# A change to a kernel

A Trainium2 kernel in raw Bass. Each change is traced through the code before it is run; then its result is given, and at the end why.

## The inputs

The reference program's inputs, by name, type and shape:

~~~text
x: float32 [128, 32, 512]
cond_512: float32 [128, 64]
L0_cond_weights: float32 [4, 32, 32, 3]
L0_cond_biases: float32 [4, 32]
L0_cond_mod_w: float32 [4, 32, 64]
L0_cond_mod_b: float32 [4, 32]
L0_ffn_w_gate_up: float32 [2752, 512]
L0_ffn_w_down: float32 [512, 1376]
L1_cond_weights: float32 [4, 32, 32, 3]
L1_cond_biases: float32 [4, 32]
L1_cond_mod_w: float32 [4, 32, 64]
L1_cond_mod_b: float32 [4, 32]
L1_ffn_up: float32 [16, 32, 128]
L1_ffn_down: float32 [16, 128, 32]
L1_ffn_perm: int32 [512]
~~~

## The kernel

This version passes the check below. Parts that the changes do not touch are left out, as marked.

~~~python
from contextlib import ExitStack
import numpy as np
import concourse.bass as bass
from concourse import mybir
F32 = mybir.dt.float32
F32R = mybir.dt.float32r
I32 = mybir.dt.int32
ALU = mybir.AluOpType
ACT = mybir.ActivationFunctionType
BATCH, CH, LEN = 128, 32, 512
P = 128
J = 4
NBLK = LEN // J
STYLE = 64
KT = 3
LAYERS = 4
SCALE = float(1.0 / np.sqrt(CH * KT ** 2))
EPS = 1e-8
BLUR = [0.125, 0.375, 0.375, 0.125]
TB = 16
TOK = TB * CH
TURNS = BATCH // TB
GB = 4
GROUPS = BATCH // GB
SUBS = TB // GB
HB = TB // 2
HN = HB * CH
INNER = NBLK - 2
TQ, TL, TU = 5, 7, 9
WINDOWS = 3 * J
FF = 1376
FCH = [(c, min(P, FF - c)) for c in range(0, FF, P)]
NF = len(FCH)
HEADS, HM = 16, 128
HPQ = P // CH
SEG = 3
NX, N1, NY, NZ, NV, NVB = 12, 10, 17, 14, 12, 9
A0, A1, A2, A3, D3, D1, S2, S3 = range(8)
NTAB = 8
def compose_coefficients():
    kb = np.convolve(np.array(BLUR), np.array(BLUR)) * 2.0
    c = np.zeros((TQ, KT, TL), np.float32)
    for q in range(TQ):
        for k in range(KT):
            for la in range(TL):
                at = 2 * (la - 3) + 4 + k - q
                if 0 <= at < len(kb):
                    c[q, k, la] = kb[at]
    return c
class Sems:
    def __init__(self, ctx, nc, L):
        def sem(name):
            return ctx.enter_context(nc.semaphore(f"{name}_{L}"))
# ... lines 54 to 62 left out
        self.piece_in = [sem(f"piece_in{i}") for i in range(4)]
        self.piece_hi = sem("piece_hi")
# ... lines 65 to 69 left out
        self.out_done = [sem(f"out_done{s}") for s in range(SUBS)]
# ... lines 71 to 90 left out
            self.up_high = sem("up_high")
# ... lines 92 to 100 left out
E_DMAS = J * J
STEPS = 6
STEP_SQ, STEP_SUMS, STEP_TAB, STEP_A4 = 11, 12, 25, 26
STEP_LIFT = 36
STEP_STYLED = 47
# ... lines 106 to 111 left out
        self.before = vec_before
# ... lines 113 to 126 left out
def build(nc, d, out):
    x1_dram = nc.dram_tensor("x1_scratch", [BATCH, CH, J, NBLK], F32, kind="Internal").ap()
    x_of = [d["x0"], x1_dram]
    y_of = [x1_dram, out]
    a4_dram = [nc.dram_tensor(f"a4_rows_{L}", [BATCH, CH], F32, kind="Internal").ap() for L in range(2)]
    edge_dram = [nc.dram_tensor(f"edge_rows_{L}", [2 * SEG, J, GROUPS, GB, CH], F32, kind="Internal").ap()
                 for L in range(2)]
    MM = nc.tensor.matmul
    V = nc.vector
    with ExitStack() as top:
        def sb(name, shape, dt=F32, c=top):
            return c.enter_context(nc.sbuf_tensor(name, shape, dt))
        bank = [top.enter_context(nc.psum_tensor(f"bank{i}", [P, 512], F32)) for i in range(8)]
        sems = [Sems(top, nc, L) for L in range(2)]
        zeroed = top.enter_context(nc.semaphore("zeroed"))
        pick_in = top.enter_context(nc.semaphore("pick_in"))
        zeros_ready = top.enter_context(nc.semaphore("zeros_ready"))
        pick_ready = top.enter_context(nc.semaphore("pick_ready"))
# ... lines 145 to 181 left out
        def by_layer(v):
            return v.rearrange("p (l n) -> p l n", l=LAYERS)
# ... lines 184 to 190 left out
        class Link:
            def __init__(self, eng, vec):
                self.eng, self.vec, self.done = eng, vec, 0
            def __call__(self, ins):
                self.done += 1
                ins.then_inc(self.vec, 1)
                self.eng.wait_ge(self.vec, self.done)
            def at(self, step):
                assert self.done == step, (self.done, step)
        def load_styles(sp, L):
            S = sems[L]
            for dst, src in ((cond, d["cond"]), (modw, d["modw"][L]), (wio, d["wio"][L]),
                             (modb[:], d["modb"][L])):
                sp.dma_start(dst, src).then_inc(S.style_in, 16)
        def load_lifts(sp, L):
            S = sems[L]
            for dst, src in ((w2r[:], d["w2r"][L]), (coef[:], d["coef"]), (w4[:], d["w4"][L]),
                             (bias[:], d["bias"][L]), (ident[:], d["ident"]), (lift1, d["lift1"][L]),
                             (lift3a[:], d["lift3a"][L]), (lift3b[:], d["lift3b"][L])):
                sp.dma_start(dst, src).then_inc(S.lift_in, 16)
        N_STYLE, N_LIFT = 4, 8
        def load_a4(q, L, t):
            q.dma_start(a4[:], a4_dram[L].rearrange("b o -> (b o)")[bass.ds(t * TOK, TOK)]
                        .partition_broadcast(KT * CH)).then_inc(sems[L].a4_in, 16)
        def spread(sp, L, hh):
            for g in range(J):
                tiles = 3 if g == 0 else 2
                for j in range(J):
                    sp.dma_start(taps_e[CH * j:CH * (j + 1), g + j:g + j + J * (tiles - 1) + 1:J,
                                        hh * HN:(hh + 1) * HN],
                                 h3[CH * g:CH * (g + 1), 0:tiles, :]).then_inc(sems[L].e_in[hh], 16)
        def style_products(pe, L, b):
            pe.wait_ge(sems[L].style_in, 16 * N_STYLE)
            for l in range(LAYERS):
                last = MM(b[:, l * BATCH:(l + 1) * BATCH], modw[:, l, :], cond, start=True, stop=True)
            last.then_inc(sems[L].prods, 1)
        def style_sums(pe, L, b):
            pe.wait_ge(sems[L].vec, STEP_SQ)
            for l in range(LAYERS):
                last = MM(b[:, l * BATCH:(l + 1) * BATCH], wsq[:, l, :, :].rearrange("p r o -> p (r o)"),
                          sq[:, l, :], start=True, stop=True)
            last.then_inc(sems[L].prods, 1)
        def style_flip(pe, L, b):
            pe.wait_ge(sems[L].vec, STEP_TAB)
            pe.wait_ge(sems[L].lift_in, 16 * N_LIFT)
            nc.tensor.transpose(b[:, 0:CH], tab2[0:CH, 0, :], ident[0:CH, 0:CH]).then_inc(sems[L].prods, 1)
        def style_root(act, L):
            act.wait_ge(sems[L].vec, STEP_SUMS)
            nc.scalar.activation(dj, va, ACT.Sqrt).then_inc(sems[L].roots, 1)
        def style_factors_1(dve, L, link, b):
            S = sems[L]
# ... lines 242 to 254 left out
        def style_factors_2(dve, L, link, b):
            S = sems[L]
# ... lines 257 to 270 left out
        def style_factors_3(dve, L, link, b):
            S = sems[L]
# ... lines 273 to 287 left out
        def style_factors_4(dve, L, link):
            for r in range(GB):
                q = slice(CH * r, CH * (r + 1))
                link(V.tensor_copy(tg[q, 0:D3, :], tab[q, :, r::GB]))
                link(V.tensor_copy(tg[q, D3:NTAB, :], tab2[q, :, r::GB]))
            for n, f in enumerate((D1, S2, S3)):
                link(V.tensor_scalar(bt[:, n, :], tg[:, f, :], bias[:, n:n + 1], None, ALU.mult))
        def step(pe, L, t, n, banks):
            S = sems[L]
            a, b = banks
            hh, st = divmod(n, 3)
            if n > 0:
                pe.wait_ge(S.kept, STEPS * t + n)
            if st == 0:
                pe.wait_ge(S.seed, 4 * t + 2 * (hh + 1))
                MM(a[:, 0:HN], lift1[:, 0:P], r0, start=True, stop=True)
                last = MM(a[0:CH, HN:2 * HN], lift1[:, P:P + CH], r0, start=True, stop=True)
            if st == 1:
                la, lb = (x.rearrange("p a b -> p (a b)") for x in (lift2a[:], lift2b))
                for c0, at in ((0, 0), (3 * CH, HN)):
                    MM(a[:, at:at + HN], la[:, c0:c0 + P], h1a[:], start=True, stop=False)
                    last = MM(a[:, at:at + HN], lb[:, c0:c0 + P], h1b, start=False, stop=True)
            if st == 2:
                MM(a[:, 0:HN], lift3b[:, 0:P], h2b[:], start=True, stop=True)
                MM(a[:, HN:2 * HN], lift3a[:, 0:P], h2a[:], start=True, stop=False)
                MM(a[:, HN:2 * HN], lift3b[:, P:2 * P], h2b[:], start=False, stop=True)
                last = MM(b[0:CH, 0:HN], lift3a[:, P:P + CH], h2a[:], start=True, stop=True)
            last.then_inc(S.lifted, 1)
        def first_matrix(dve, L, t, hh):
            S = sems[L]
            f = tab[0:KT * CH, A3, bass.ds(t * TB + hh * HB, HB)].unsqueeze(2).to_broadcast([KT * CH, HB, CH])
            w = w4[:].unsqueeze(1).to_broadcast([KT * CH, HB, CH])
            V.tensor_tensor(r0.rearrange("p (b o) -> p b o", b=HB), w, f, ALU.mult).then_inc(S.seed, 1)
            dve.wait_ge(S.a4_in, 16 * t + 16)
            dve.wait_ge(S.seed, 4 * t + 2 * hh + 1)
            V.tensor_tensor(r0, r0, a4[:, hh * HN:(hh + 1) * HN], ALU.mult).then_inc(S.seed, 1)
        def keep(dve, L, t, n, banks):
            S = sems[L]
            a, b = banks
            hh, st = divmod(n, 3)
            dve.wait_ge(S.lifted, STEPS * t + n + 1)
            if st == 2 and not (isinstance(t, int) and t == 0 and hh == 0):
                dve.wait_ge(S.e_in[1 - hh], 16 * E_DMAS * t + 16 * E_DMAS * hh)
            tiles = {0: ((h1a[:], a, 0, P), (h1b, a, HN, CH)),
                     1: ((h2a[:], a, 0, P), (h2b[:], a, HN, P)),
                     2: ((h3[:, 0, :], a, 0, P), (h3[:, 1, :], a, HN, P), (h3[0:CH, 2, :], b, 0, CH))}[st]
            for dst, src, at, m in tiles:
                f = tab[0:m, (A2, A1, A0)[st], bass.ds(t * TB + hh * HB, HB)].unsqueeze(2).to_broadcast([m, HB, CH])
                last = V.tensor_tensor(dst.rearrange("p (b o) -> p b o", b=HB),
                                       src[0:m, at:at + HN].rearrange("p (b o) -> p b o", b=HB), f, ALU.mult)
            last.then_inc(S.kept, 1)
            if n == 0:
                first_matrix(dve, L, t, 1)
        def net_tiles(steps, one, two, ta, bd, e, banks, net_in):
            G = steps.groups
            wide = G * SEG
            def view(t, n):
                return t[:, 0:wide * n].rearrange("p (g s n) -> p g s n", g=G, s=SEG)
            return {"nx": view(one, NX), "n1": view(two, N1), "ny": view(one, NY), "nz": view(two, NZ),
                    "nv": view(one, NV), "nvb": view(two, NVB), "ta": ta, "view": view,
                    "no": ta[:, 0:SEG * G * J].rearrange("p (s j g) -> p s g j", s=SEG, j=J),
                    "bd": bd.rearrange("p (l n) -> p l n", n=P),
                    "e": e.rearrange("p (r s n) -> p r s n", r=2, s=SEG),
                    "steps": steps, "banks": banks, "net_in": net_in}
        def net_products(pe, L, T, stage):
            S = sems[L]
            bd, at = T["bd"], T["steps"]
            G = at.groups
            banks = T["banks"][stage]
            def taps(dst, l, ks, moving):
                for n, (k, src) in enumerate(zip(ks, moving)):
                    last = MM(dst, bd[:, l * KT + k, :], src, start=(n == 0), stop=(n == len(ks) - 1))
                last.then_inc(S.net, 1)
            def win(t, g0, gn, a, n):
                return T[t][:, g0:g0 + gn, :, a:a + n].rearrange("p g s n -> p (g s) n")
            def cols(b, gn, n):
                return b[:, 0:gn * SEG * n].rearrange("p (g n) -> p g n", n=n)
# ... lines 365 to 388 left out
        def net_values(dve, L, T, link, stage):
            S = sems[L]
            at = T["steps"]
            G = at.groups
            own = slice(at.g0, at.g0 + G)
            banks = T["banks"].get(stage)
            def evacuate(b, dst, g0, gn, n, fa_, fb_):
                src = b[:, 0:gn * SEG * n].rearrange("p (g s n) -> p g s n", g=gn, s=SEG)
                g = slice(at.g0 + g0, at.g0 + g0 + gn)
                x = tg[:, fa_, g].unsqueeze(2).unsqueeze(3).to_broadcast([P, gn, SEG, n])
                y = bt[:, fb_, g].unsqueeze(2).unsqueeze(3).to_broadcast([P, gn, SEG, n])
                link(V.tensor_tensor(dst, src, x, ALU.mult))
                link(V.tensor_tensor(dst, dst, y, ALU.add))
            def blur(dst, src, n, gain):
                w = [src[:, :, :, t:t + n].rearrange("p g s n -> p (g s) n") for t in range(4)]
                o = dst[:, :, :, 0:n].rearrange("p g s n -> p (g s) n")
                u = T["view"](T["ta"], n).rearrange("p g s n -> p (g s) n")
                link(V.tensor_tensor(u, w[1], w[2], ALU.add))
                link(V.tensor_scalar(u, u, gain * BLUR[1], None, ALU.mult))
                link(V.tensor_tensor(o, w[0], w[3], ALU.add))
                link(V.scalar_tensor_tensor(o, o, gain * BLUR[0], u, ALU.mult, ALU.add))
# ... lines 410 to 457 left out
            if stage == 5:
# ... lines 459 to 462 left out
                link.at(at.edge)
        def net_left(pe, L, T, stage):
            at = T["steps"]
            pe.wait_ge(sems[L].vec, (at.x, at.one, at.y, at.v, at.o, at.edge)[stage])
        def store_edges(sp, L, T, stored):
            at = T["steps"]
            sp.wait_ge(sems[L].vec, at.edge)
            G = at.groups
            for j in range(J):
                sp.dma_start(edge_dram[L][:, j, at.g0:at.g0 + G, :, :].rearrange("r g b o -> g r (b o)"),
                             T["e"][j * G:(j + 1) * G].rearrange("p r s n -> p (r s) n").bitcast(F32)
                             ).then_inc(sems[L].edge_out, 16)
            sp.wait_ge(sems[L].edge_out, 16 * J * stored)
        def load_x(sp, L, t):
            for j in range(J):
                sp.dma_start(xin[CH * j:CH * (j + 1), :, :],
                             x_of[L][bass.ds(t * TB, TB), :, j, :].rearrange("b c n -> c b n")
                             ).then_inc(sems[L].x_in, 16)
        def load_rows(sp, L, t):
            for j in range(J):
                sp.dma_start(rows[:].bitcast(F32).rearrange("r g (b j o) -> r (g b) j o", b=GB, j=J)[:, :, j, :],
                             edge_dram[L][:, j, bass.ds(t * SUBS, SUBS), :, :].rearrange("r g b o -> r (g b) o")
                             ).then_inc(sems[L].rows_in, 16)
        def load_res(sp, L, t, s, res):
            NR = res.shape[1]
            x_rows = x_of[L].rearrange("b c j n -> (b c) (j n)")
            sp.dma_start(res[:, s % NR, :], x_rows[bass.ds(t * TOK + s * P, P), :]).then_inc(sems[L].res_in[s % NR], 16)
        def store_out(sp, L, t, s, res):
            NR = res.shape[1]
            y_rows = y_of[L].rearrange("b c j n -> (b c) (j n)")
            sp.wait_ge(sems[L].out_ready, SUBS * t + s + 1 + OUT0)
            sp.dma_start(y_rows[bass.ds(t * TOK + s * P, P), :], res[:, s % NR, :]).then_inc(sems[L].out_done[s % NR], 16)
        def reload_res(sp, L, t, s, res):
            NR = res.shape[1]
            if L == 0:
                sp.wait_ge(sems[L].ends_kept, SUBS * t + s + 1)
            sp.wait_ge(sems[L].out_done[s % NR], 16 * (SUBS // NR * t + s // NR + 1))
            load_res(sp, L, *((t, s + NR) if s + NR < SUBS else (t + 1, s + NR - SUBS)), res)
        def sync_turn(sp, L, t, res, edges=None):
            S = sems[L]
            NR = res.shape[1]
# ... lines 504 to 514 left out
        def convolve(pe, L, t, zero_rows=None):
            S = sems[L]
# ... lines 517 to 533 left out
            if zero_rows is not None:
                pe.wait_ge(S.rows_in, 16 * J * t + 16 * J)
                for g in range(SUBS):
                    MM(bank[g][:, :], pick[:], rows[:, g, :], start=False, stop=True).then_inc(S.conv_ready, 1)
        def three(dst, w_hi, w_lo, m_hi, m_lo, first, final):
            MM(dst, w_hi, m_hi, start=first, stop=False)
            MM(dst, w_hi, m_lo, start=False, stop=False)
            return MM(dst, w_lo, m_hi, start=False, stop=final)
        def z_view(z, g):
            return z[:, :, P * g:P * (g + 1)].rearrange("p j (b o) -> p b j o", b=GB)
        def z_bank(g):
            return bank[g][:, :].rearrange("p (b j o) -> p b j o", b=GB, j=J)
        def z_high_parts(act, L, t, z_hi):
            for g in range(SUBS):
                act.wait_ge(sems[L].conv_ready, SUBS * t + g + 1)
                nc.scalar.activation(z_view(z_hi, g), z_bank(g), ACT.Copy).then_inc(sems[L].z_high, 1)
        def z_low_parts(dve, L, t, z_hi, z_lo):
            for g in range(SUBS):
                dve.wait_ge(sems[L].z_high, SUBS * t + g + 1)
                V.tensor_tensor(z_view(z_lo, g), z_bank(g), z_view(z_hi, g).bitcast(F32),
                                ALU.subtract).then_inc(sems[L].z_ready, 1)
        def add_residual(dve, L, t, res, banks, end=None):
            S = sems[L]
            NR = res.shape[1]
            for s in range(SUBS):
                dve.wait_ge(S.acc_ready, SUBS * t + s + 1)
                if end is not None and s >= 2:
                    dve.wait_ge(S.res_end_in, 16)
                    V.tensor_tensor(end[:, s % 2, :], banks[s][:, :], end[:, s % 2, :], ALU.add).then_inc(S.out_ready, 1)
                    continue
                dve.wait_ge(S.res_in[s % NR], 16 * (SUBS // NR * t + s // NR + 1))
                V.tensor_tensor(res[:, s % NR, :], banks[s][:, :], res[:, s % NR, :], ALU.add).then_inc(S.out_ready, 1)
        with ExitStack() as ctx:
            S, N = sems
            with ExitStack() as second:
                up = sb("up", [3 * CH, HEADS, HM], F32R, second)
                up_part = sb("up_part", [3 * CH, HEADS, HM], F32R, second)
                stage = sb("stage", [3 * CH, HEADS, HM], F32, second)
# ... lines 572 to 587 left out
            res = sb("res0", [P, 2, TOK], F32, ctx)
            with ExitStack() as pre:
# ... lines 590 to 593 left out
                T = net_tiles(NetSteps(0, GROUPS, STEP_STYLED, 0), before_rows[:], two, ta, bd, e,
# ... lines 595 to 606 left out
            N_GU = len(pieces)
            pieces += [(d["dn"][i0:i0 + m, :], dn_hi[0:m, i, :], dn_lo[0:m, i, :])
                       for i, (i0, m) in enumerate(FCH)]
            def pair(c):
                return bank[2 * (c % 2)], bank[2 * (c % 2) + 1]
            BRIDGE = {1: {1: ("style", 0)}, 2: {1: ("style", 1)}, 3: {1: ("style", 2)}, 4: {1: ("net", 1)},
# ... lines 613 to 615 left out
            NT = (GROUPS // 2) * SEG
# ... lines 617 to 621 left out
            def bridge_banks(c, n):
                a, b = pair(c + 1)
                return (a, b) if n != 1 else (b, a)
            with nc.Block() as block:
                @block.sync
                def _(sp):
                    load_styles(sp, 0)
                    sp.dma_start(pick_raw, d["pick"]).then_inc(pick_in, 16)
                    load_lifts(sp, 0)
                    sp.dma_start(xe1[:], d["xe0"]).then_inc(S.net_in, 16)
                    sp.dma_start(T["bd"], d["bd"][0]).then_inc(S.net_in, 16)
                    sp.wait_ge(S.vec, STEP_A4)
                    sp.dma_start(a4_dram[0], a4t[:]).then_inc(S.a4_out, 16)
                    sp.wait_ge(S.a4_out, 16)
                    sp.wait_ge(pick_ready, 1)
                    load_a4(sp, 0, 0)
                    sp.wait_ge(S.vec, STEP_STYLED)
                    load_x(sp, 0, 0)
                    sp.wait_ge(zeroed, 2)
                    for hh in range(2):
                        sp.wait_ge(S.kept, 3 * (hh + 1))
                        spread(sp, 0, hh)
                    store_edges(sp, 0, T, 1)
                    load_rows(sp, 0, 0)
                    sp.wait_ge(S.piece_lo, len(pieces))
                    for s in range(2):
                        load_res(sp, 0, 0, s, res)
                    with sp.Fori(0, TURNS - 1) as t:
                        sync_turn(sp, 0, t, res)
                    t = TURNS - 1
                    sp.wait_ge(S.conv_ready, SUBS * TURNS)
                    load_styles(sp, 1)
                    load_lifts(sp, 1)
                    sp.dma_start(T1["bd"], d["bd"][1]).then_inc(N.net_in, 16)
                    sp.wait_ge(N.vec, STEP_A4)
                    sp.dma_start(a4_dram[1], a4t[:]).then_inc(N.a4_out, 16)
                    sp.wait_ge(N.a4_out, 16)
                    load_a4(sp, 1, 0)
                    load_x(sp, 1, 0)
                    store_edges(sp, 1, T1, 1)
                    load_rows(sp, 1, 0)
                    sp.wait_ge(N.kept, 3)
                    spread(sp, 1, 0)
                    sp.wait_ge(S.second_ready, NF * TURNS)
                    x_rows = x_of[0].rearrange("b c j n -> (b c) (j n)")
                    sp.dma_start(res_end[:], x_rows[t * TOK + 2 * P:(t + 1) * TOK, :]
                                 .rearrange("(s p) n -> p s n", p=P)).then_inc(S.res_end_in, 16)
                    sp.wait_ge(N.kept, 6)
                    spread(sp, 1, 1)
                    for s in range(SUBS):
                        store_out(sp, 0, t, s, res if s < 2 else res_end)
                @block.gpsimd
                def _(pool):
                    for i, (src, hi, lo) in enumerate(pieces):
                        if i == 2:
                            nc.gpsimd.memset(taps_e[:, 0:J - 1, :], 0.0).then_inc(zeroed, 1)
                            nc.gpsimd.memset(taps_e[:, 2 * J + 1:3 * J, :], 0.0).then_inc(zeroed, 1)
                        raw = places[i % 4][0:hi.shape[0], 0:hi.shape[1]]
                        pool.wait_ge(S.piece_hi, i + 1)
                        nc.gpsimd.tensor_tensor(lo, raw, hi.bitcast(F32), ALU.subtract).then_inc(S.piece_lo, 1)
                    def keep_ends(t, s, tile):
                        pool.wait_ge(S.out_ready, SUBS * t + s + 1 + OUT0)
                        tile = tile[:, s % 2, :].rearrange("p (j n) -> p n j", j=J)
                        ends = xe1[:, bass.ds(t * SUBS + s, 1), :, :]
                        for e, n0 in ((0, 0), (1, NBLK - 2)):
                            last = nc.gpsimd.tensor_copy(ends[:, 0, e, :].rearrange("p (n j) -> p n j", j=J),
                                                         tile[:, n0:n0 + 2, :])
                        last.then_inc(S.ends_kept, 1)
                    with pool.Fori(0, TURNS - 1) as t:
                        for s in range(SUBS):
                            keep_ends(t, s, res)
                    for s in range(SUBS):
                        keep_ends(TURNS - 1, s, res if s < 2 else res_end)
                @block.tensor
                def _(pe):
# ... lines 697 to 709 left out
                    def down(t, c):
                        i0, m = FCH[c]
                        pe.wait_ge(S.hid_ready, NF * t + c + 1)
                        for s in range(SUBS):
                            hi = hid_hi[0:m, c % 2, P * s:P * (s + 1)]
                            lo = hid_lo[0:m, c % 2, P * s:P * (s + 1)]
                            last = three(bank[4 + s][:, :], hi, lo, dn_hi[0:m, c, :], dn_lo[0:m, c, :],
                                         c == 0, c == NF - 1)
                            if c == NF - 1:
                                last.then_inc(S.acc_ready, 1)
                        if c < NF - 1:
                            last.then_inc(S.down_done, 1)
                    def bridge(t, c, place):
                        kind, n = BRIDGE.get(c, {}).get(place, (None, 0))
                        if kind is not None:
                            pe.wait_ge(S.mul_done, NF * t + c)
                        if kind == "style":
                            (style_products, style_sums, style_flip)[n](pe, 1, pair(c + 1)[0])
                        if kind == "net":
                            net_products(pe, 1, T1, n)
                        if kind == "step":
                            step(pe, 1, 0, n, bridge_banks(c, n))
                    def bridge_left(c):
                        for kind, n in BRIDGE.get(c, {}).values():
                            if kind == "style":
                                pe.wait_ge(N.vec, (STEP_SQ, STEP_SUMS, STEP_A4)[n])
                            if kind == "net":
                                net_left(pe, 1, T1, n)
                            if kind == "step":
                                pe.wait_ge(N.kept, n + 1)
                    def turn(t, more):
                        pe.wait_ge(S.out_ready, SUBS * t + OUT0)
                        if more:
                            step(pe, 0, t + 1, 0, (bank[4], bank[5]))
                        pe.wait_ge(S.z_ready, SUBS * t + SUBS)
                        for c in range(NF):
                            if more and 2 <= c <= STEPS:
                                pe.wait_ge(S.kept, STEPS * t + STEPS + c)
                            if not more:
                                bridge_left(c - 1)
                                gate_up(t, c, lambda: bridge(t, c, 0))
                            else:
                                gate_up(t, c)
                            other = pair(c + 1)
                            if c >= 1:
                                pe.wait_ge(S.mul_done, NF * t + c)
                            if more and 1 <= c < STEPS:
                                step(pe, 0, t + 1, c, other)
                            if not more:
                                bridge(t, c, 1)
                            if c == 1 and more:
                                pe.wait_ge(S.kept, STEPS * t + STEPS + 1)
                            if c >= 1:
                                down(t, c - 1)
                        down(t, NF - 1)
                        pe.wait_ge(S.mul_done, NF * t + NF)
                        if more:
                            convolve(pe, 0, t + 1)
                        else:
                            convolve(pe, 1, 0)
                    style_products(pe, 0, bank[0])
                    style_sums(pe, 0, bank[1])
                    style_flip(pe, 0, bank[2])
                    first = (bank[4], bank[5])
                    step(pe, 0, 0, 0, first)
                    step(pe, 0, 0, 1, first)
                    net_products(pe, 0, T, 1)
                    step(pe, 0, 0, 2, first)
                    step(pe, 0, 0, 3, first)
                    net_products(pe, 0, T, 2)
                    step(pe, 0, 0, 4, first)
                    step(pe, 0, 0, 5, first)
                    net_products(pe, 0, T, 3)
                    net_products(pe, 0, T, 4)
# ... lines 784 to 789 left out
                    pe.wait_ge(S.piece_lo, len(pieces))
                    with pe.Fori(0, TURNS - 1) as t:
                        turn(t, True)
                    turn(TURNS - 1, False)
                @block.scalar
                def _(act):
                    def load_piece(i):
                        src, hi, lo = pieces[i]
                        act.dma_start(places[i % 4][0:hi.shape[0], 0:hi.shape[1]], src).then_inc(S.piece_in[i % 4], 16)
                    for i in range(4):
                        load_piece(i)
                    act.wait_ge(pick_in, 16)
                    nc.scalar.activation(pick[:], pick_raw, ACT.Copy).then_inc(pick_ready, 1)
                    style_root(act, 0)
                    for i, (src, hi, lo) in enumerate(pieces):
                        act.wait_ge(S.piece_in[i % 4], 16 * (i // 4 + 1))
                        nc.scalar.activation(hi, places[i % 4][0:hi.shape[0], 0:hi.shape[1]],
                                             ACT.Copy).then_inc(S.piece_hi, 1)
                        if i >= 1 and i + 3 < len(pieces):
                            act.wait_ge(S.piece_lo, i)
                            load_piece(i + 3)
                    act.wait_ge(zeroed, 1)
                    nc.scalar.activation(zero_rows, taps_e[CH:CH + 2 * SEG, 0, :], ACT.Copy).then_inc(zeros_ready, 1)
                    def turn(t, more):
                        if more:
                            act.wait_ge(S.seed, 4 * t + 4)
                            load_a4(act, 0, t + 1)
                        z_high_parts(act, 0, t, z_hi)
                        for c in range(NF):
                            m = FCH[c][1]
                            act.wait_ge(S.first_ready, NF * t + c + 1)
                            if c >= 2:
                                act.wait_ge(S.hid_ready, NF * t + c - 1)
                            nc.scalar.activation(hid[0:m, c % 2, :], pair(c)[0][0:m, :], ACT.Silu).then_inc(S.act_done, 1)
                            if not more and c == 2:
                                style_root(act, 1)
                    with act.Fori(0, TURNS - 1) as t:
                        turn(t, True)
                    turn(TURNS - 1, False)
                    act.wait_ge(S.second_ready, NF * TURNS)
                    for dst, src in ((prow_i[:], d["perm_row"].partition_broadcast(P)), (pcol_i[:], d["perm_col"]),
                                     (posrow[:], d["pos_row"].partition_broadcast(P)), (poscol[:], d["pos_col"])):
                        act.dma_start(dst, src).then_inc(N.piece_in[1], 16)
                    act.dma_start(stage[:], d["up"]).then_inc(N.piece_in[0], 16)
                    act.dma_start(bd_1[:], d["bd"][1]).then_inc(N.net_in, 16)
                    act.dma_start(hd[:], d["hd"]).then_inc(N.piece_in[2], 16)
                @block.vector
                def _(dve):
# ... lines 838 to 840 left out
                    style_factors_3(dve, 0, link, bank[2])
                    first = (bank[4], bank[5])
                    dve.engine_nop().then_inc(S.out_ready, OUT0)
                    first_matrix(dve, 0, 0, 0)
                    style_factors_4(dve, 0, link)
                    keep(dve, 0, 0, 0, first)
                    net_values(dve, 0, T, link, 0)
                    keep(dve, 0, 0, 1, first)
                    net_values(dve, 0, T, link, 1)
                    keep(dve, 0, 0, 2, first)
                    keep(dve, 0, 0, 3, first)
                    keep(dve, 0, 0, 4, first)
                    net_values(dve, 0, T, link, 2)
                    keep(dve, 0, 0, 5, first)
                    for n in range(3, 6):
                        net_values(dve, 0, T, link, n)
                    next_link = Link(dve, N.vec)
                    def bridge(c, place):
# ... lines 859 to 865 left out
                        if kind == "net":
                            net_values(dve, 1, T1, next_link, n)
                        if kind == "step":
                            if n == 0:
                                first_matrix(dve, 1, 0, 0)
                            keep(dve, 1, 0, n, bridge_banks(c, n))
                    def hidden(t, c, m):
                        k = c % 2
                        if c >= 2:
                            dve.wait_ge(S.down_done, (NF - 1) * t + c - 1)
                        V.tensor_copy(hid_hi[0:m, k, :], hid[0:m, k, :]).then_inc(S.high_done, 1)
                        dve.wait_ge(S.high_done, NF * t + c + 1)
                        V.tensor_tensor(hid_lo[0:m, k, :], hid[0:m, k, :], hid_hi[0:m, k, :].bitcast(F32),
                                        ALU.subtract).then_inc(S.hid_ready, 1)
                    def turn(t, more):
                        if more:
                            first_matrix(dve, 0, t + 1, 0)
                        z_low_parts(dve, 0, t, z_hi, z_lo)
                        if more:
                            keep(dve, 0, t + 1, 0, (bank[4], bank[5]))
                        for c in range(NF):
                            m = FCH[c][1]
                            if not more:
                                bridge(c, 0)
                            dve.wait_ge(S.act_done, NF * t + c + 1)
                            dve.wait_ge(S.second_ready, NF * t + c + 1)
                            V.tensor_tensor(hid[0:m, c % 2, :], hid[0:m, c % 2, :], pair(c)[1][0:m, :],
                                            ALU.mult).then_inc(S.mul_done, 1)
                            dve.wait_ge(S.mul_done, NF * t + c + 1)
                            hidden(t, c, m)
                            other = pair(c + 1)
                            if more and 1 <= c < STEPS:
                                keep(dve, 0, t + 1, c, other)
                            if not more:
                                bridge(c, 1)
                        add_residual(dve, 0, t, res, bank[4:8], None if more else res_end)
                    with dve.Fori(0, TURNS - 1) as t:
                        turn(t, True)
                    turn(TURNS - 1, False)
        with ExitStack() as ctx:
            B, S = sems
            sb("second_tiles", [P, second_bytes // 4], F32, ctx)
            res = sb("res1", [P, SUBS, TOK], F32, ctx)
            wide = (GROUPS // 2) * SEG
            one, two, ta = (sb(f"net_{n}_1", [P, w], F32, ctx)[:] for n, w in
                            (("one", wide * NY), ("two", wide * NZ), ("ta", wide * NZ)))
            e = sb("net_e_1", [GROUPS // 2 * J, 2 * SEG * P], F32R, ctx)[:]
            z_hi = sb("z_hi_1", [P, J, TOK], F32R, ctx)
            z_lo = sb("z_lo_1", [P, J, TOK], F32R, ctx)
            NH = 2 * HPQ
            STEP_AT = {1: 1, 4: 2, 6: 3, 9: 4, 11: 5}
            hid = sb("hid1", [P, NH, TOK], F32, ctx)
            tp = sb("tp", [3 * CH, NH, TOK], F32R, ctx)
            warm = sb("warm", [P, 1], F32, ctx)
            y_hi = sb("y_hi", [P, J, TOK], F32R, ctx)
            y_lo = sb("y_lo", [P, J, TOK], F32R, ctx)
            cbanks = (bank[6], bank[7])
            T2 = net_tiles(NetSteps(GROUPS // 2, GROUPS // 2, T1["steps"].edge, T1["steps"].p_end),
                           one, two, ta, bd_1[:], e, {1: cbanks[1:2], 2: cbanks, 3: cbanks, 4: cbanks[1:2],
                                                 5: cbanks[0:1]}, 32)
            NET_AT = {0: 1, 2: 2, 8: 3, 12: 4, 15: 5}
            STEP_AT_FIRST = {1: 1, 4: 2, 6: 3, 9: 4, 11: 5}
            obanks = (bank[0], bank[1], bank[6], bank[7])
            with nc.Block() as block:
                @block.sync
                def _(sp):
                    for s in range(2):
                        sp.wait_ge(B.out_done[s], 16 * (2 * TURNS))
                    for s in range(SUBS):
                        load_res(sp, 1, 0, s, res)
                    sync_turn(sp, 1, 0, res, T2)
                    with sp.Fori(1, TURNS - 1) as t:
                        sync_turn(sp, 1, t, res)
                    for s in range(SUBS):
                        store_out(sp, 1, TURNS - 1, s, res)
                    for s in range(SUBS):
                        sp.wait_ge(S.out_done[s], 16 * TURNS)
                @block.gpsimd
                def _(pool):
                    G = nc.gpsimd
                    for i in range(4):
                        h = slice(4 * i, 4 * i + 4)
                        pool.wait_ge(S.piece_hi, i + 1)
                        low = slice(2 * CH, 3 * CH)
                        G.tensor_tensor(up[low, h, :], stage[low, h, :], up_part[low, h, :].bitcast(F32),
                                        ALU.subtract).then_inc(S.piece_lo, 1)
                    pool.wait_ge(S.piece_in[1], 16 * 4)
                    pool.wait_ge(S.piece_lo, 4)
                    G.tensor_copy(pcol[:], pcol_i[:]).then_inc(S.onehot, 1)
                    pool.wait_ge(S.onehot, 1)
                    for j in range(J):
                        G.tensor_scalar(scatter[:, j, :], posrow[:], pcol[:, j:j + 1], None, ALU.is_equal).then_inc(S.onehot, 1)
                @block.tensor
                def _(pe):
                    def permute(t, q):
                        if q >= 2:
                            pe.wait_ge(S.t_ready, HEADS * t + HPQ * (q - 1))
                        dst = bank[q % 2][:, :]
                        for j in range(J):
                            w = gather[:, j, P * q:P * (q + 1)]
                            MM(dst, w, z_hi[:, j, :], start=(j == 0), stop=False)
                            last = MM(dst, w, z_lo[:, j, :], start=False, stop=(j == J - 1))
                        last.then_inc(S.perm_ready, 1)
                    def head_up(t, h):
                        pe.wait_ge(S.t_ready, HEADS * t + h + 1)
                        if h >= 2:
                            pe.wait_ge(S.act_done, HEADS * t + h - 1)
                        MM(bank[2 + h % 2][:, :], up[:, h, :], tp[:, h % NH, :],
                           start=True, stop=True).then_inc(S.first_ready, 1)
                    def heads_down(t, q):
                        pe.wait_ge(S.act_done, HEADS * t + HPQ * (q + 1))
                        if q >= 2:
                            pe.wait_ge(S.y_ready, J * t + q - 1)
                        for r in range(HPQ):
                            h = HPQ * q + r
                            last = MM(bank[4 + q % 2][CH * r:CH * (r + 1), :], hd[:, h, :], hid[:, h % NH, :],
                                      start=True, stop=True)
                        last.then_inc(S.sum_ready, 1)
                    def turn(t, more, first=False):
                        pe.wait_ge(S.out_ready, SUBS * t + OUT0)
                        if more:
                            step(pe, 1, t + 1, 0, cbanks)
                        pe.wait_ge(S.z_ready, SUBS * t + SUBS)
                        if first:
                            pe.wait_ge(S.gathers, 1 + J)
                        permute(t, 0)
                        permute(t, 1)
                        if first:
                            pe.wait_ge(S.up_high, 4)
                            pe.wait_ge(S.piece_lo, 4)
                            pe.wait_ge(S.piece_in[2], 16)
                        for h in range(HEADS + 2):
                            if h < HEADS:
                                head_up(t, h)
                            if h in (3, 7):
                                permute(t, 2 + h // 4)
                            steps = STEP_AT_FIRST if first else STEP_AT
                            if first and (h in NET_AT or h in steps):
                                pe.wait_ge(S.kept, STEPS + 1 + sum(a < h for a in steps))
                                net_left(pe, 1, T2, sum(a < h for a in NET_AT))
                            if more and h in steps:
                                step(pe, 1, t + 1, steps[h], cbanks)
                            if first and h in NET_AT:
                                net_products(pe, 1, T2, NET_AT[h])
                            if h >= 5 and h % 4 == 1:
                                heads_down(t, (h - 5) // 4)
                        if more:
                            pe.wait_ge(S.kept, STEPS * t + 2 * STEPS)
                        if first:
                            net_left(pe, 1, T2, 5)
                            pe.wait_ge(S.onehot, 1 + J)
                        for qs in (range(J - 1), range(J - 1, J)):
                            for s in range(SUBS):
                                for q in qs:
                                    if s == 0:
                                        pe.wait_ge(S.y_ready, J * t + q + 1)
                                    MM(obanks[s][:, :], y_hi[:, q, P * s:P * (s + 1)], scatter[:, q, :],
                                       start=(q == 0), stop=False)
                                    last = MM(obanks[s][:, :], y_lo[:, q, P * s:P * (s + 1)], scatter[:, q, :],
                                              start=False, stop=(q == J - 1))
                                if q == J - 1:
                                    last.then_inc(S.acc_ready, 1)
                        if more:
                            pe.wait_ge(S.out_ready, SUBS * t + 2 + OUT0)
                            convolve(pe, 1, t + 1)
                    turn(0, True, True)
                    with pe.Fori(1, TURNS - 1) as t:
                        turn(t, True)
                    turn(TURNS - 1, False)
                def split_high(act, t, h):
                    src = bank[h // HPQ % 2][CH * (h % HPQ):CH * (h % HPQ + 1), :]
                    if h % HPQ == 0:
                        act.wait_ge(S.perm_ready, J * t + h // HPQ + 1)
                    if h >= NH:
                        act.wait_ge(S.first_ready, HEADS * t + h - NH + 1)
                    if h % 2 == 0:
                        nc.scalar.activation(tp[2 * CH:3 * CH, h % NH, :], src, ACT.Copy)
                    nc.scalar.activation(tp[0:CH, h % NH, :], src, ACT.Copy).then_inc(S.t_high, 1)
                def split_low(dve, t, h):
                    src = bank[h // HPQ % 2][CH * (h % HPQ):CH * (h % HPQ + 1), :]
                    high = tp[0:CH, h % NH, :].bitcast(F32)
                    dve.wait_ge(S.t_high, HEADS * t + h + 1)
                    last = V.tensor_tensor(tp[CH:2 * CH, h % NH, :], src, high, ALU.subtract)
                    if h % 2 == 1:
                        last = V.tensor_copy(tp[2 * CH:3 * CH, h % NH, :], high)
                    last.then_inc(S.t_ready, 1)
                @block.scalar
                def _(act):
                    act.wait_ge(S.piece_in[0], 16)
                    for i in range(4):
                        h = slice(4 * i, 4 * i + 4)
                        nc.scalar.activation(up_part[2 * CH:3 * CH, h, :], stage[2 * CH:3 * CH, h, :],
                                             ACT.Copy).then_inc(S.piece_hi, 1)
                        nc.scalar.activation(up[0:2 * CH, h, :], stage[0:2 * CH, h, :], ACT.Copy).then_inc(S.up_high, 1)
                    def turn(t, more):
                        if more:
                            act.wait_ge(S.seed, 4 * t + 4)
                            load_a4(act, 1, t + 1)
                        nc.scalar.activation(warm[:], bias[:, 0:1], ACT.Gelu)
                        z_high_parts(act, 1, t, z_hi)
                        for h in range(HPQ):
                            split_high(act, t, h)
                        for h in range(HEADS + 2):
                            if h < HEADS:
                                act.wait_ge(S.first_ready, HEADS * t + h + 1)
                                if h >= NH:
                                    act.wait_ge(S.sum_ready, J * t + h // HPQ - 1)
                                nc.scalar.activation(hid[:, h % NH, :], bank[2 + h % 2][:, :], ACT.Gelu).then_inc(S.act_done, 1)
                            if h + HPQ < HEADS:
                                split_high(act, t, h + HPQ)
                            if h >= 5 and h % 4 == 1:
                                q = (h - 5) // 4
                                act.wait_ge(S.sum_ready, J * t + q + 1)
                                nc.scalar.activation(y_hi[:, q, :], bank[4 + q % 2][:, :], ACT.Copy).then_inc(S.y_high, 1)
                    with act.Fori(0, TURNS - 1) as t:
                        turn(t, True)
                    turn(TURNS - 1, False)
                @block.vector
                def _(dve):
                    link = Link(dve, S.vec)
                    link.done = T1["steps"].edge
                    dve.engine_nop().then_inc(S.out_ready, OUT0)
                    dve.wait_ge(S.piece_in[1], 16 * 4)
                    V.tensor_copy(prow[:], prow_i[:]).then_inc(S.gathers, 1)
                    dve.wait_ge(S.gathers, 1)
                    for j in range(J):
                        V.tensor_scalar(gather[:, j, :], prow[:], poscol[:, j:j + 1], None, ALU.is_equal).then_inc(S.gathers, 1)
                    def turn(t, more, first=False):
                        if more:
                            first_matrix(dve, 1, t + 1, 0)
                        z_low_parts(dve, 1, t, z_hi, z_lo)
                        if first:
                            net_values(dve, 1, T2, link, 0)
                        if more:
                            keep(dve, 1, t + 1, 0, cbanks)
                        for h in range(HPQ):
                            split_low(dve, t, h)
                        for h in range(HEADS + 2):
                            steps = STEP_AT_FIRST if first else STEP_AT
                            if more and h in steps:
                                keep(dve, 1, t + 1, steps[h], cbanks)
                            if first and h in NET_AT:
                                net_values(dve, 1, T2, link, NET_AT[h])
                            if h + HPQ < HEADS:
                                split_low(dve, t, h + HPQ)
                            if h >= 5 and h % 4 == 1:
                                q = (h - 5) // 4
                                dve.wait_ge(S.y_high, J * t + q + 1)
                                V.tensor_tensor(y_lo[:, q, :], bank[4 + q % 2][:, :], y_hi[:, q, :].bitcast(F32),
                                                ALU.subtract).then_inc(S.y_ready, 1)
                        add_residual(dve, 1, t, res, obanks)
                    turn(0, True, True)
                    with dve.Fori(1, TURNS - 1) as t:
                        turn(t, True)
                    turn(TURNS - 1, False)
def layouts(x, cond_512, w, perm, L1_ffn_up, L1_ffn_down, L0_ffn_w_gate_up, L0_ffn_w_down):
    f = np.float32
# ... lines 1123 to 1128 left out
    for weights, biases, mod_w, mod_b in w:
        per["modw"].append(np.tile(mod_w.transpose(2, 0, 1), (1, 1, J)))
        per["modb"].append(np.tile(mod_b.T, (J, 1)))
        per["bias"].append(np.tile(biases.T, (GB, 1)))
# ... lines 1133 to 1145 left out
        per["w2r"].append(np.tile(weights[1].transpose(1, 2, 0), (J, 1, 1)))
# ... lines 1147 to 1175 left out
    a["up"] = np.tile(L1_ffn_up.transpose(1, 0, 2), (3, 1, 1))
# ... lines 1177 to 1182 left out
def kernel(x, cond_512, L0_cond_weights, L0_cond_biases, L0_cond_mod_w, L0_cond_mod_b, L0_ffn_w_gate_up,
           L0_ffn_w_down, L1_cond_weights, L1_cond_biases, L1_cond_mod_w, L1_cond_mod_b, L1_ffn_up,
           L1_ffn_down, L1_ffn_perm):
    import concourse.bacc as bacc
    from concourse.bass_utils import run_bass_kernel_spmd
    w = [(L0_cond_weights, L0_cond_biases, L0_cond_mod_w, L0_cond_mod_b),
         (L1_cond_weights, L1_cond_biases, L1_cond_mod_w, L1_cond_mod_b)]
    w = [tuple(np.asarray(v) for v in layer) for layer in w]
    arrays, natural = layouts(np.asarray(x), np.asarray(cond_512), w, np.asarray(L1_ffn_perm),
                              np.asarray(L1_ffn_up), np.asarray(L1_ffn_down),
                              np.asarray(L0_ffn_w_gate_up), np.asarray(L0_ffn_w_down))
    nc = bacc.Bacc("TRN2", target_bir_lowering=False, num_devices=1, dynamic_dma_scratch_size=1024)
    ins, d = {}, {}
    for name, v in arrays.items():
        v = np.ascontiguousarray(v)
        ins[f"in_{name}"] = v
        d[name] = nc.dram_tensor(f"in_{name}", v.shape, mybir.dt.from_np(v.dtype), kind="ExternalInput").ap()
    out = nc.dram_tensor("out_y", [BATCH, CH, J, NBLK], F32, kind="ExternalOutput").ap()
# ... lines 1201 to 1205 left out
~~~

## The check

Each version is built for the chip and then run in the instruction-level simulator with its race detector on. The run must end, and the outputs must be finite and agree with the reference within bounds. A version can fail by a data race, a semaphore race, a deadlock, NaN or inf, wrong values, a read of memory that it has not written, or a refusal by the build. The simulator fills memory that was never written with NaN and refuses most reads of bytes that still belong to an earlier tile.

## Change 1, to the kernel above

~~~diff
--- before.py
+++ after.py
@@ -913,7 +913,7 @@
             z_hi = sb("z_hi_1", [P, J, TOK], F32R, ctx)
             z_lo = sb("z_lo_1", [P, J, TOK], F32R, ctx)
             NH = 2 * HPQ
-            STEP_AT = {1: 1, 4: 2, 6: 3, 9: 4, 11: 5}
+            STEP_AT = {0: 1, 2: 2, 6: 3, 9: 4, 13: 5}
             hid = sb("hid1", [P, NH, TOK], F32, ctx)
             tp = sb("tp", [3 * CH, NH, TOK], F32R, ctx)
             warm = sb("warm", [P, 1], F32, ctx)
@@ -923,8 +923,8 @@
             T2 = net_tiles(NetSteps(GROUPS // 2, GROUPS // 2, T1["steps"].edge, T1["steps"].p_end),
                            one, two, ta, bd_1[:], e, {1: cbanks[1:2], 2: cbanks, 3: cbanks, 4: cbanks[1:2],
                                                  5: cbanks[0:1]}, 32)
-            NET_AT = {0: 1, 2: 2, 8: 3, 12: 4, 15: 5}
-            STEP_AT_FIRST = {1: 1, 4: 2, 6: 3, 9: 4, 11: 5}
+            NET_AT = {1: 1, 5: 2, 9: 3, 13: 4, 15: 5}
+            STEP_AT_FIRST = {2: 1, 3: 2, 7: 3, 11: 4, 14: 5}
             obanks = (bank[0], bank[1], bank[6], bank[7])
             with nc.Block() as block:
                 @block.sync
@@ -983,13 +983,15 @@
                         last.then_inc(S.sum_ready, 1)
                     def turn(t, more, first=False):
                         pe.wait_ge(S.out_ready, SUBS * t + OUT0)
-                        if more:
+                        if more and not first:
                             step(pe, 1, t + 1, 0, cbanks)
                         pe.wait_ge(S.z_ready, SUBS * t + SUBS)
                         if first:
                             pe.wait_ge(S.gathers, 1 + J)
                         permute(t, 0)
                         permute(t, 1)
+                        if first:
+                            step(pe, 1, t + 1, 0, cbanks)
                         if first:
                             pe.wait_ge(S.up_high, 4)
                             pe.wait_ge(S.piece_lo, 4)
@@ -1051,18 +1053,23 @@
                     last.then_inc(S.t_ready, 1)
                 @block.scalar
                 def _(act):
-                    act.wait_ge(S.piece_in[0], 16)
-                    for i in range(4):
-                        h = slice(4 * i, 4 * i + 4)
-                        nc.scalar.activation(up_part[2 * CH:3 * CH, h, :], stage[2 * CH:3 * CH, h, :],
-                                             ACT.Copy).then_inc(S.piece_hi, 1)
-                        nc.scalar.activation(up[0:2 * CH, h, :], stage[0:2 * CH, h, :], ACT.Copy).then_inc(S.up_high, 1)
-                    def turn(t, more):
+                    for s in range(2):
+                        act.wait_ge(B.out_done[s], 16 * (2 * TURNS))
+                    def split_up():
+                        act.wait_ge(S.piece_in[0], 16)
+                        for i in range(4):
+                            h = slice(4 * i, 4 * i + 4)
+                            nc.scalar.activation(up_part[2 * CH:3 * CH, h, :], stage[2 * CH:3 * CH, h, :],
+                                                 ACT.Copy).then_inc(S.piece_hi, 1)
+                            nc.scalar.activation(up[0:2 * CH, h, :], stage[0:2 * CH, h, :], ACT.Copy).then_inc(S.up_high, 1)
+                    def turn(t, more, first=False):
                         if more:
                             act.wait_ge(S.seed, 4 * t + 4)
                             load_a4(act, 1, t + 1)
                         nc.scalar.activation(warm[:], bias[:, 0:1], ACT.Gelu)
                         z_high_parts(act, 1, t, z_hi)
+                        if first:
+                            split_up()
                         for h in range(HPQ):
                             split_high(act, t, h)
                         for h in range(HEADS + 2):
@@ -1077,12 +1084,15 @@
                                 q = (h - 5) // 4
                                 act.wait_ge(S.sum_ready, J * t + q + 1)
                                 nc.scalar.activation(y_hi[:, q, :], bank[4 + q % 2][:, :], ACT.Copy).then_inc(S.y_high, 1)
-                    with act.Fori(0, TURNS - 1) as t:
+                    turn(0, True, True)
+                    with act.Fori(1, TURNS - 1) as t:
                         turn(t, True)
                     turn(TURNS - 1, False)
                 @block.vector
                 def _(dve):
                     link = Link(dve, S.vec)
+                    for s in range(2):
+                        dve.wait_ge(B.out_done[s], 16 * (2 * TURNS))
                     link.done = T1["steps"].edge
                     dve.engine_nop().then_inc(S.out_ready, OUT0)
                     dve.wait_ge(S.piece_in[1], 16 * 4)
@@ -1091,15 +1101,18 @@
                     for j in range(J):
                         V.tensor_scalar(gather[:, j, :], prow[:], poscol[:, j:j + 1], None, ALU.is_equal).then_inc(S.gathers, 1)
                     def turn(t, more, first=False):
-                        if more:
+                        if more and not first:
                             first_matrix(dve, 1, t + 1, 0)
                         z_low_parts(dve, 1, t, z_hi, z_lo)
                         if first:
+                            first_matrix(dve, 1, t + 1, 0)
                             net_values(dve, 1, T2, link, 0)
-                        if more:
+                        if more and not first:
                             keep(dve, 1, t + 1, 0, cbanks)
                         for h in range(HPQ):
                             split_low(dve, t, h)
+                        if first:
+                            keep(dve, 1, t + 1, 0, cbanks)
                         for h in range(HEADS + 2):
                             steps = STEP_AT_FIRST if first else STEP_AT
                             if more and h in steps:
~~~

### Trace

1. The diff, hunk by hunk.
 - `STEP_AT` becomes {0:1, 2:2, 6:3, 9:4, 13:5}. It places steps of turns 1 and later on `cbanks` (banks 6 and 7).
 - `NET_AT` becomes {1:1, 5:2, 9:3, 13:4, 15:5} and `STEP_AT_FIRST` becomes {2:1, 3:2, 7:3, 11:4, 14:5}. They touch banks 6 and 7, `kept`, `lifted`, `vec` and `net`.
 - PE: in the first turn, `step(pe, 1, t + 1, 0, cbanks)` moves behind `permute(t, 1)`.
 - ACT: two waits on `B.out_done` are added, the splitting of `up` moves into `split_up()` behind `z_high_parts`, and turn 0 leaves the loop.
 - DVE head: two waits on `B.out_done` are added.
 - DVE turn: in the first turn, `first_matrix` follows `z_low_parts` and `keep` 0 follows the four `split_low` calls.

2. Can `B.out_done[s] >= 16 * (2 * TURNS)` be reached? `store_out` uses `s % NR` with NR = 2 for `res`, and `res_end` is indexed `s % 2` as well. Each turn gives each of the two semaphores two stores, so 8 turns give 16 stores and 256. The wait asks for 16*16 = 256. All stores are issued by SP in the first block, and none waits on second-block work: `out_ready` comes from `add_residual` of the first block. The wait is for the full total, so no partial count of an in-flight DMA can meet it early. Closed.

3. Can the start of turn 0 lock up? The layer-1 seeds of turn 0 stand at 4 from the bridge (the bridge is partly left out; `first_matrix` adds 2 per half).
 - ACT waits `S.seed` 4, issues `load_a4(act, 1, 1)` and `a4_in` goes to 32. It then runs `z_high_parts`, which needs `conv_ready` 1..4 from the first block's convolve.
 - DVE adds OUT0, makes the gathers, runs `z_low_parts` (`z_ready` 4), then `first_matrix(1, 1, 0)`: seed 5, wait `a4_in` 32, wait seed 4+0+1 = 5, seed 6.
 - PE waits `z_ready` 4 and `gathers` 5, permutes into banks 0 and 1, then step 0 waits seed 4*1+2 = 6.
 No party waits on a later item of another. It closes.

4. Does the delayed `split_up` starve anyone? It waits only on `piece_in[0]` 16, whose DMA ACT issued in the first block. GpSimd waits `piece_hi` i+1 and gives `piece_lo` 4, then `pcol` and the scatter. PE asks `up_high` 4 and `piece_lo` 4 only after step 0 and before `head_up(0)`. PE's permutes ran before that, so `perm_ready` lets ACT's `split_high` proceed after `split_up`. `up` rows 0:64 are written by ACT and 64:96 by GpSimd, both awaited by PE. No cycle.

5. Is DVE's late `keep` 0 reached? The four `split_low` calls wait `t_high` 1..4, from ACT's `split_high` 0..3, which needs `perm_ready` 1 and no `first_ready` (h < NH = 8). Then `keep` 0 waits `lifted` 6+0+1 = 7, PE's step 0. It writes `h1a` and `h1b`, gives `kept` 7, and runs `first_matrix(..., 1)`: seed 8. Rewriting `r0` there is safe, since `lifted` 7 is the completion of its last reader. ACT's next `load_a4` waits seed 4*1+4 = 8, after both halves have read `a4`.

6. Who shares banks 6 and 7 in turn 0? PE's guards are `kept >= 7 + steps before h` and `net_left(nets before h)`.
 - h=1: kept 7, vec x; net 1 in bank 7.
 - h=2: kept 7, vec one; step 1 in bank 6, its own wait is 7.
 - h=3: kept 8, vec one; step 2 in bank 6 and `b[0:CH]` of bank 7. Net 1 left bank 7 at `at.one`.
 - h=5: kept 9, vec one; net 2 in both.
 - h=7: kept 9, vec y; step 3 in bank 6.
 - h=9: kept 10, vec y; net 3 in both.
 - h=11: kept 10, vec v; step 4 in bank 6.
 - h=13: kept 11, vec v; net 4 in bank 7.
 - h=14: kept 11, vec o; step 5 in both.
 - h=15: kept 12, vec o; net 5 in bank 6.
 Then `kept` 12 and `net_left` 5 precede the scatter into `obanks`. The Trainium skill says that two engines meeting in a bank and quadrant at one time is an error even on other columns; each handover here waits for the earlier reader's completion. The bodies of `net_values` and `net_products` are partly left out, but the tuple in `net_left` ties one vec level to each stage. No conflict.

7. Do PE and DVE meet the work in the same order? The two new dictionaries have no common key, and both engines take the same h. PE at h runs `head_up(h)`, then the step or net. DVE at h runs the keep or net values, then `split_low(h+4)`. `head_up(3)` needs `t_ready` 4, given before the loop. `permute` 2 at h=3 needs `t_ready` 4 and precedes step 2. `permute` 3 at h=7 needs `t_ready` 8, given at DVE's h=3 after keep 2, whose step PE issues at h=3. At h=13 `head_up` needs `t_ready` 14, given at DVE's h=9. Closed.

8. Does a keep block a y stage? At h=13 PE's `heads_down(2)` needs `y_ready` 1, from DVE's h=5. At h=17 it needs 2, from h=9. ACT at h=12 needs `sum_ready` 2, from PE's h=9. All lie behind.

9. Steady turns: for t=1, step 0 waits seed 10 and `out_ready` 4+OUT0, so banks 6 and 7 are drained. Step 1 at h=0 waits `kept` 13, given by keep 0 ahead of the splits. DVE's keep 1 needs PE's `head_up(0)` first, and `t_ready` of head 0 precedes the loop. Steps at 2, 6, 9 and 13 each wait their previous keep, and `kept` 18 precedes the scatter. The same numbers hold for t=6; t=7 has no steps.

10. Could `keep` 5 wait for a spread that SP has not reached? In turn 0 it waits `e_in[0]` 256+256 = 512, a spread of the half kept at count 9. `sync_turn` is partly left out. Edge completion came after keep 5 before (15 against 11) and does still (15 against 14), so SP is asked for nothing in a new order. Keep 2 at h=3 waits `e_in[1]` 256, already issued in the first block.

11. ACT's peeled loop: `turn(0)`, Fori 1 to 6, then 7 cover eight turns, with all waits computed from t. The new `first` default is False, so `split_up` runs once.

12. Weighing: no fault was met. The riskiest new access is step 2 at h=3, writing bank 7 while net 1's result may be there; `net_left` with stage 1 closes it, as stage 4 does for step 5 at h=14. The forecast is a pass, with a remainder of doubt in `sync_turn` and the net stage bodies.

Verdict before the run: it passes the check (chance of passing: 89 in 100).

### Result

The version passed the check.

## Why change 1 passed

A near version failed with a data race:

~~~text
RaceCondition: Single-core race (core 0)
WRITE(y_lo) without proper synchronization with prior op READ(res0) that updates out_done0_0 to 240, but this WRITE only waited on out_done0_0 >= 224. The prior op is SDMA packets on HWDGE queue of SP (qSPDynamicHW) engines 0,1,2,3,4,5,6,7,8,9,10,11,12,13,14,15 (#459 on engine 0).
Prior Instruction I-366 :  SP DMACopy wait:S[out_ready_0]>=30 out=[dt.float32@x1_scratch_set+1835008:[[512, 128], [1, 512]]] in=[dt.float32@res0_set:[[1024, 128], [1, 512]]] queue=qSPDynamicHW mode=Copy oob_is_err=True cce_op=AluOpType.bypass single_packet=False ant_dge_precooked=True  update:S[out_done0_0]+=16
[cut]
~~~

From that version to this one (the hunks that bear on the fault; 5 others are left out):

~~~diff
--- before.py
+++ after.py
@@ -924,6 +924,6 @@
                            one, two, ta, bd_1[:], e, {1: cbanks[1:2], 2: cbanks, 3: cbanks, 4: cbanks[1:2],
                                                  5: cbanks[0:1]}, 32)
-            NET_AT = {1: 1, 4: 2, 9: 3, 13: 4, 15: 5}
-            STEP_AT_FIRST = {0: 1, 2: 2, 6: 3, 11: 4, 14: 5}
+            NET_AT = {1: 1, 5: 2, 9: 3, 13: 4, 15: 5}
+            STEP_AT_FIRST = {2: 1, 3: 2, 7: 3, 11: 4, 14: 5}
             obanks = (bank[0], bank[1], bank[6], bank[7])
             with nc.Block() as block:
@@ -1052,11 +1054,14 @@
                 @block.scalar
                 def _(act):
-                    act.wait_ge(S.piece_in[0], 16)
-                    for i in range(4):
-                        h = slice(4 * i, 4 * i + 4)
-                        nc.scalar.activation(up_part[2 * CH:3 * CH, h, :], stage[2 * CH:3 * CH, h, :],
-                                             ACT.Copy).then_inc(S.piece_hi, 1)
-                        nc.scalar.activation(up[0:2 * CH, h, :], stage[0:2 * CH, h, :], ACT.Copy).then_inc(S.up_high, 1)
-                    def turn(t, more):
+                    for s in range(2):
+                        act.wait_ge(B.out_done[s], 16 * (2 * TURNS))
+                    def split_up():
+                        act.wait_ge(S.piece_in[0], 16)
+                        for i in range(4):
+                            h = slice(4 * i, 4 * i + 4)
+                            nc.scalar.activation(up_part[2 * CH:3 * CH, h, :], stage[2 * CH:3 * CH, h, :],
+                                                 ACT.Copy).then_inc(S.piece_hi, 1)
+                            nc.scalar.activation(up[0:2 * CH, h, :], stage[0:2 * CH, h, :], ACT.Copy).then_inc(S.up_high, 1)
+                    def turn(t, more, first=False):
                         if more:
                             act.wait_ge(S.seed, 4 * t + 4)
@@ -1084,4 +1092,6 @@
                 def _(dve):
                     link = Link(dve, S.vec)
+                    for s in range(2):
+                        dve.wait_ge(B.out_done[s], 16 * (2 * TURNS))
                     link.done = T1["steps"].edge
                     dve.engine_nop().then_inc(S.out_ready, OUT0)
~~~

The fragile place is SBUF reuse across the blocks. `res0` belongs to the first block's `ctx`, and the message shows that `y_lo` of the second block takes its bytes. The near version's message names the pair: I-366 reads `res0` for turn 7, s = 0 (offset 1835008 = 7 × 262144) and raises `out_done0_0` to 240, while the write of `y_lo` had waited only for 224.

The vector and scalar queues of that version had no wait on `B.out_done`. In the kernel before the change the protection was likely indirect. `keep` 5 waits `e_in[0]` at 512, a spread that SP likely issues in `sync_turn` (left out), behind its own wait for 256. It stood at h = 11, ahead of the `y_lo` writes at h = 13 and 17. The near version moved it to h = 14, so the write at h = 13 lost that order. Which `y_lo` write collided is inferred.

The passing version also has `keep` 5 at h = 14. It is kept right by `dve.wait_ge(B.out_done[s], 16 * (2 * TURNS))`, which stands before all second-block vector work and asks for 256, the full total of 16 stores per semaphore. The same wait on the scalar queue also orders `y_lo`, through `y_high`. The rule is the message's: an engine's write over reused bytes must be synchronized with the DMA's read of them, here by a wait that covers that DMA's increment, its own or another engine's.

On a chip. No chip run of this version is shown, and a pass in the simulator leaves that open.

The trace in hindsight. The forecast was right, but the real risk was not closed. Step 2 counted the new waits correctly at 256, yet asked only whether they can be reached, not which bytes they protect. Step 10 had the decisive numbers, `keep` 5 moving from h = 11 to 14 and its wait for 512, and did not set them against the `y_lo` writes. Step 12 named bank 7 as the riskiest place; the near run points to `y_lo` over `res0`.

Step 9 is false in "The same numbers hold for t=6": there the seed wait is 30, the first `kept` wait 43 and the last 48.

Steps 6 and 10 leaned on left-out bodies of `net_products`, `net_values` and `sync_turn`; the pass settles those doubts for the simulator only.

To carry over. When a change moves a step whose wait indirectly orders later writes, check every buffer of the new block that reuses bytes an earlier block's DMA still reads, and find for each writing engine a wait that covers that DMA's increment, its own or another engine's that reaches it through later signals.
